# A change to a kernel

A Trainium2 kernel in Tile for eight cores. Each change is traced through the code before it is run; then its result is given, and at the end why.

## The inputs

From the reference program:

~~~python
kernel_name = 'mk_adaln_d1_jaxref_r4_7e2388'
~~~

The reference program's inputs, by name, type and shape, before any split over the cores:

~~~text
L0_attn_query: bfloat16 [4, 2048, 256]
L0_attn_Wq: bfloat16 [256, 256]
L0_attn_Wk: bfloat16 [256, 256]
L0_attn_Wv: bfloat16 [256, 256]
L0_attn_Wo: bfloat16 [256, 256]
L0_attn_lambda_q1: bfloat16 [8]
L0_attn_lambda_k1: bfloat16 [8]
L0_attn_lambda_q2: bfloat16 [8]
L0_attn_lambda_k2: bfloat16 [8]
L0_attn_subln_w: bfloat16 [16]
L0_ffn_weight: bfloat16 [256, 256]
L0_c: bfloat16 [4, 256]
L0_wmod: bfloat16 [256, 1536]
~~~

## The kernel

This version passes the check below. Parts that the changes do not touch are left out, as marked.

~~~python
# ... lines 1 to 3 stand in the diff
from concourse.libnrt import PhysicalAddress, get_dma_mask_from_physical, logical_to_physical_core_id
from concourse.masks import make_identity
F32 = mybir.dt.float32
BF16 = mybir.dt.bfloat16
I16 = mybir.dt.int16
AF = mybir.ActivationFunctionType
ALU = mybir.AluOpType
AX = mybir.AxisListType
LAMBDA_INIT = float(0.8 - 0.6 * np.exp(-0.3 * 12))
EPS = 1e-5
QSCALE = float(8 ** -0.5 * 128.0 * np.log2(np.e))
# ... lines 15 to 23 left out
def kernel(tc, ins, outs):
    nc = tc.nc
    out = outs[0]
    xq = ins["L0_attn_query"]
    pid = nc.partition_id()
    half = pid % 2
    with (
        tc.tile_pool(name="const", bufs=1) as cp,
# ... lines 32 to 40 stand in the diff
        wmod_v = ins["L0_wmod"][:, :].rearrange("(o p) f -> p o f", p=128)
        cT = cp.tile([128, 2], BF16, name="cT")
        lamv = cp.tile([128, 4, 8], BF16, name="lamv")
        subrow = cp.tile([128, 16], BF16, name="subrow")
        def load_x(hx, j):
            src_off = half * 1024 if hx == 0 else (1 - half) * 1024
            xv = xq[0, bass.ds(src_off, 1024), :].rearrange("(p t) e -> p t e", p=128)
            nc.sync.dma_start(out=x_t[hx][:, 4 * j:4 * j + 4, :], in_=xv[:, 4 * j:4 * j + 4, :])
        def load_w(name, eng):
            t = cp.tile([128, 2, 256], BF16, name="n_" + name)
            eng.dma_start(out=t[:], in_=ins[name][:, :].rearrange("(o p) e -> p o e", p=128))
            return t
# ... lines 53 to 62 stand in the diff
        for j, nm in enumerate(("q1", "k1", "q2", "k2")):
            nc.sync.dma_start(out=lamv[:, j, :],
                              in_=ins["L0_attn_lambda_" + nm][:].partition_broadcast(128))
        nc.sync.dma_start(out=subrow[:], in_=ins["L0_attn_subln_w"][:].partition_broadcast(128))
        nc.sync.dma_start(out=wmod[:, :, 512:1536], in_=wmod_v[:, :, 512:1536])
        wo_n = load_w("L0_attn_Wo", nc.sync)
        wf_n = load_w("L0_ffn_weight", nc.sync)
        ident = cp.tile([128, 128], BF16, name="ident")
        epsb = cp.tile([128, 1], F32, name="epsb")
        nc.gpsimd.memset(epsb[:], EPS)
        make_identity(nc, ident[:])
        mask4 = cp.tile([128, 4], F32, name="mask4")
        v_t = [cp.tile([128, 4, 16, 32], BF16, name=f"v{sc}") for sc in range(4)]
        v0_t = [cp.tile([128, 4, 16, 32], BF16, name=f"w{sc}") for sc in range(4)]
        ones = cp.tile([128, 128], F32, name="ones")
        def v_pads(sc):
            for vt, one in ((v_t[sc], 1.0), (v0_t[sc], C0)):
                nc.gpsimd.memset(vt[:].bitcast(F32)[:, :, :, 8:16], 0.0)
                nc.gpsimd.memset(vt[:, :, :, 16:17], one)
        mod = cp.tile([128, 12], F32, name="mod")
        opc = cp.tile([128, 4], F32, name="opc")
        silu = cp.tile([128, 2], BF16, name="silu")
        kT = [cp.tile([128, 2, 512], BF16, name=f"kT{sc}") for sc in range(4)]
        qm = [cp.tile([128, 2, 4, 512], BF16, name=f"qm{t}") for t in range(2)]
# ... lines 87 to 99 stand in the diff
                                     rhs=silu[:, o:o + 1], start=(o == 0), stop=(o == 1))
            nc.vector.tensor_copy(mod[:, j0:j1], pmod[:, j0:j1])
        def transpose_w(src, pt):
            for o in range(2):
                for e in range(2):
                    nc.tensor.transpose(pt[:, 256 * e + 128 * o:256 * e + 128 * o + 128],
                                        src[:, o, 128 * e:128 * e + 128], ident[:])
        def bn(sc, ts):
            if sc not in lnb:
                lnb[sc] = wp.tile([128, 4, 2], F32, name="mv")
            for t in ts:
                st = wp.tile([128, 6], F32, name="st")
                nc.vector.bn_stats(out=st[:], in_=x_t[sc // 2][:, (sc % 2) * 4 + t, :])
                nc.vector.bn_aggr(out=lnb[sc][:, t, :], in_=st[:])
        def ln_scal(mv):
            rs = wp.tile([128, 4], F32, name="rs")
            rstd_of(rs[:], mv[:, :, 1], 1.0)
            nmr = wp.tile([128, 4], F32, name="nmr")
            nc.vector.scalar_tensor_tensor(out=nmr[:], in0=mv[:, :, 0], scalar=-1.0, in1=rs[:],
                                           op0=ALU.mult, op1=ALU.mult)
            return rs, nmr
        def ln_norm(sc, engs):
            rs, nmr = ln_scal(lnb.pop(sc))
            xh = wp.tile([128, 4, 256], BF16, name="xh")
            for t in range(4):
                engs[t].tensor_scalar(out=xh[:, t, :], in0=x_t[sc // 2][:, (sc % 2) * 4 + t, :],
# ... lines 126 to 139 stand in the diff
                                     scale=opc[:, k + e:k + e + 1])
            else:
                nc.vector.tensor_scalar(out=dst, in0=px, scalar1=opc[:, k + e:k + e + 1],
                                        scalar2=mod[:, 3 * k + e:3 * k + e + 1], op0=ALU.mult, op1=ALU.add)
        def proj(dst, w, sc, f):
            for e in range(2):
                nc.tensor.matmul(dst, lhsT=w[:, 256 * e + 128 * f:256 * e + 128 * f + 128], rhs=xTs[sc][:, e, :],
                                 start=(e == 0), stop=(e == 1))
        def v_mm(pv, sc, tp):
            for t in range(2):
                for e in range(2):
                    nc.tensor.matmul(pv[:, 256 * t:256 * t + 256],
                                     lhsT=xTs[sc][:, e, 128 * (2 * tp + t):128 * (2 * tp + t) + 128],
                                     rhs=wvT[:, 256 * e:256 * e + 256], start=(e == 0), stop=(e == 1))
            return v_t[sc][:, 2 * tp:2 * tp + 2, :, 0:16], pv[:].rearrange("p (t h d) -> p t h d", t=2, d=16)
        def v0_of(sc):
            nc.gpsimd.tensor_scalar(out=v0_t[sc][:, :, :, 0:16], in0=v_t[sc][:, :, :, 0:16],
                                    scalar1=C0, scalar2=0.0, op0=ALU.mult, op1=ALU.add)
        def mask_q(eng, tch, c, i):
            eng.tensor_scalar(out=qm[tch][:, c, i, :], in0=qts[(tch, c)][:], scalar1=mask4[:, i:i + 1],
                              scalar2=0.0, op0=ALU.mult, op1=ALU.add)
        cf = cp.tile([128, 2], F32, name="cf")
        sg = cp.tile([128, 2], F32, name="sg")
        wkT = cp.tile([128, 512], BF16, name="wkT")
        wqT = cp.tile([128, 512], BF16, name="wqT")
        wvT = cp.tile([128, 512], BF16, name="wvT")
        pool_ops, vec_ops = nc.gpsimd, nc.vector
# ... lines 167 to 213 stand in the diff
                pk = bank("pk")
                proj(pk[:], wkT, sc, 0)
                nc.vector.tensor_copy(kT[sc][:, 0, :], pk[:])
            return [tr, k0] + v_items(sc)
        def v_items(sc):
            def vv(tp):
                pv = bank("pv")
                nc.vector.tensor_copy(*v_mm(pv, sc, tp))
                if tp == 1:
                    v0_of(sc)
            return [lambda: vv(0), lambda: vv(1)]
        def k1(sc):
            pk = bank("pk")
            proj(pk[:], wkT, sc, 1)
            nc.vector.tensor_copy(kT[sc][:, 1, :], pk[:])
        def q_item(tch, c):
            pq = bank("pq")
            proj(pq[:], wqT, tch, c)
            qts[(tch, c)] = wp.tile([128, 512], BF16, name="qt", bufs=4)
            nc.vector.tensor_copy(qts[(tch, c)][:], pq[:])
# ... lines 234 to 240 stand in the diff
        subs = cp.tile([128, 1], F32, name="subs")
        wabs = cp.tile([128, 2, 256], F32, name="wabs")
        wsum = cp.tile([128, 1], F32, name="wsum")
        wsc = cp.tile([128, 1], F32, name="wsc")
        hsc = cp.tile([128, 2], F32, name="hsc")
        gsc = cp.tile([128, 2], F32, name="gsc")
        tpos = cp.tile([128, 2, 256], BF16, name="tpos")
        tneg = cp.tile([128, 2, 256], BF16, name="tneg")
        def w_lam():
            lp = cp.tile([128, 2, 8], F32, name="lp")
            ls = cp.tile([128, 2], F32, name="ls")
            nc.vector.tensor_mul(lp[:, 0, :], lamv[:, 0, :], lamv[:, 1, :])
            nc.vector.tensor_mul(lp[:, 1, :], lamv[:, 2, :], lamv[:, 3, :])
            nc.vector.tensor_reduce(out=ls[:], in_=lp[:], op=ALU.add, axis=AX.X)
            nc.scalar.activation(ls[:], ls[:], AF.Exp)
# ... lines 256 to 262 stand in the diff
                g, ab = gate[:, k:k + 2], g_abs[:, k:k + 2]
                nc.vector.scalar_tensor_tensor(out=ab, in0=mod[:, j:j + 2], scalar=-1.0, in1=mod[:, j:j + 2],
                                               op0=ALU.mult, op1=ALU.max)
                nc.vector.tensor_scalar(out=g, in0=mod[:, j:j + 2], scalar1=0.0, scalar2=2.0,
                                        op0=ALU.is_ge, op1=ALU.mult)
            nc.vector.tensor_scalar_max(g_abs[:], g_abs[:], 0.25)
            nc.vector.scalar_tensor_tensor(out=gate[:], in0=gate[:], scalar=-1.0, in1=g_abs[:],
                                           op0=ALU.add, op1=ALU.mult)
        def w_sub():
            sel = cp.tile([128, 16], F32, name="sel")
            nc.vector.tensor_reduce(out=sel[:], in_=ident[:].rearrange("p (j d) -> p d j", d=16),
                                    op=ALU.add, axis=AX.X)
            nc.vector.tensor_mul(sel[:], sel[:], subrow[:])
            nc.vector.tensor_reduce(out=subs[:], in_=sel[:], op=ALU.add, axis=AX.X)
            nc.vector.tensor_scalar_mul(subs[:], subs[:], 1.0 - LAMBDA_INIT)
        def w_o1():
            for o in range(2):
                nc.vector.tensor_scalar_mul(wo_s[:, o, :], wo_n[:, o, :], gate[:, o:o + 1])
        def w_o2():
            pt = bank("pt", "d", BF16)
            transpose_w(wo_s, pt)
            nc.vector.tensor_scalar_mul(woT[:].rearrange("p e f -> p (e f)"), pt[:, 0:512], subs[:, 0:1])
        def w_f1():
            nc.vector.scalar_tensor_tensor(out=wabs[:], in0=wf_n[:], scalar=-1.0, in1=wf_n[:],
                                           op0=ALU.mult, op1=ALU.max)
        def w_f2():
            nc.vector.tensor_reduce(out=wsum[:], in_=wabs[:], op=ALU.add, axis=AX.XY)
        def w_f3():
            pws = bank("pws")
            nc.tensor.matmul(pws[:, 0:1], lhsT=ones[:], rhs=wsum[:], start=True, stop=True)
            nc.vector.tensor_scalar(out=wsc[:], in0=pws[:, 0:1], scalar1=1.0 / 65536.0, scalar2=EPS,
                                    op0=ALU.mult, op1=ALU.max)
# ... lines 295 to 297 left out
        def w_f4():
            nc.vector.tensor_scalar(out=tpos[:], in0=wf_n[:], scalar1=hsc[:, 0:1], scalar2=None, op0=ALU.is_gt)
            nc.vector.tensor_scalar(out=tneg[:], in0=wf_n[:], scalar1=hsc[:, 1:2], scalar2=None, op0=ALU.is_lt)
        def w_f5():
            nc.vector.tensor_sub(tpos[:], tpos[:], tneg[:])
        def w_f6():
            for o in range(2):
                nc.vector.tensor_scalar_mul(tpos[:, o, :], tpos[:, o, :], gsc[:, o:o + 1])
        def w_f7():
            pt = bank("pt", "d", BF16)
            transpose_w(tpos, pt)
            nc.vector.tensor_copy(wfT[:].rearrange("p e f -> p (e f)"), pt[:, 0:512])
        def masks2(tch, c, i):
            mask_q(vec_ops, tch, c, i)
            mask_q(vec_ops, tch, c, i + 1)
        yt = [cp.tile([128, 4, 256], BF16, name=f"y{t}") for t in range(2)]
        x2 = cp.tile([128, 4, 256], F32, name="x2")
# ... lines 315 to 321 stand in the diff
            ut = wp.tile([128, 16, 32], F32, name="ut", bufs=3)
            nc.vector.transpose(out=ut[:].rearrange("p b d -> p (b d)"), in_=av[:])
            rec = recs[tch][:, 4 * c + i, :]
            def scaled(k):
                un = wp.tile([128, 16, 16], F32, name=f"un{k}")
                nc.vector.tensor_mul(un[:], ut[:, :, 0:16],
                                     pair["rec"].unsqueeze(2).to_broadcast([128, 16, 16]))
                pair[k] = un
            def even():
                nc.vector.reciprocal(out=rec, in_=ut[:, :, 16])
                pair["rec"] = rec
                scaled(0)
            def odd():
                nc.vector.reciprocal(out=rec, in_=ut[:, :, 16])
                rl = wp.tile([128, 16], F32, name="rl")
                nc.vector.tensor_scalar_mul(rl[:], rec, nlam[:, 0:1])
                pair["rec"] = rl[:]
                scaled(1)
            def odd2():
                at = wp.tile([128, 16, 16], F32, name="at")
                nc.vector.tensor_add(at[:], pair[0][:], pair[1][:])
                pair["at"] = at
            def odd3():
                sq = wp.tile([128, 16, 16], F32, name="sq", bufs=1)
                nc.vector.tensor_mul(sq[:], pair["at"][:], pair["at"][:])
                ms = wp.tile([128, 16], F32, name="ms")
                nc.vector.tensor_reduce(out=ms[:], in_=sq[:], op=ALU.add, axis=AX.X)
                pair["ms"] = ms
            def odd4():
                rstd_of(pair["ms"][:], pair["ms"][:], 1.0 / 16.0)
            def odd5():
                nc.vector.tensor_mul(an[:, c, :, i // 2, :], pair["at"][:],
                                     pair["ms"][:].unsqueeze(2).to_broadcast([128, 16, 16]))
            def odd6():
                nc.vector.transpose(out=aT[:, c, :], in_=an[:, c].rearrange("p b i d -> p (b i d)"))
            urgent.extend([even] if i % 2 == 0 else [odd, odd2, odd3, odd4, odd5] + ([odd6] if i == 3 else []))
        def epi_items(tch):
            mv = {}
            def po(t):
                p = bank("po")
                for k in range(2):
                    for e in range(2):
                        nc.tensor.matmul(p[:, 256 * k:256 * k + 256],
                                         lhsT=aT[:, e, 128 * (t + k):128 * (t + k) + 128], rhs=woT[:, e, :],
                                         start=(e == 0), stop=(e == 1))
                nc.vector.tensor_tensor(out=x2[:, t:t + 2, :], in0=p[:].rearrange("p (t f) -> p t f", t=2),
                                        in1=x_t[0][:, 4 * tch + t:4 * tch + t + 2, :], op=ALU.add)
            def stats(t):
                if t == 0:
                    mv["mv"] = wp.tile([128, 4, 2], F32, name="mv")
                st = wp.tile([128, 6], F32, name="st")
                nc.vector.bn_stats(out=st[:], in_=x2[:, t, :])
                nc.vector.bn_aggr(out=mv["mv"][:, t, :], in_=st[:])
            def scal():
                mv["rs"], mv["nmr"] = ln_scal(mv["mv"])
                mv["xh"] = wp.tile([128, 4, 256], BF16, name="xh")
            def norm(t):
                nc.vector.tensor_scalar(out=mv["xh"][:, t, :], in0=x2[:, t, :],
                                        scalar1=mv["rs"][:, t:t + 1], scalar2=mv["nmr"][:, t:t + 1],
# ... lines 381 to 387 stand in the diff
            def pf(t):
                p = bank("pf")
                for k in range(2):
                    for e in range(2):
                        nc.tensor.matmul(p[:, 256 * k:256 * k + 256],
                                         lhsT=mv["xT"][:, e, 128 * (t + k):128 * (t + k) + 128], rhs=wfT[:, e, :],
# ... lines 394 to 407 stand in the diff
            def early():
                for t in range(4):
                    nc.tensor.matmul(accs[t], lhsT=ident[:], rhs=x_t[0][:, 4 * tch + t, :], start=True, stop=False)
                    part(t, 0, False, False)
            def late():
                for t in range(4):
                    part(t, 1, False, True)
                xh = wp.tile([128, 4, 256], BF16, name="xh")
                xT = wp.tile([128, 2, 512], BF16, name="xT", bufs=1)
                mv = wp.tile([128, 4, 2], F32, name="mv")
                rs = wp.tile([128, 4], F32, name="rs")
                nmr = wp.tile([128, 4], F32, name="nmr")
                def a(t):
                    st = wp.tile([128, 6], F32, name="st")
                    nc.vector.bn_stats(out=st[:], in_=accs[t])
                    nc.vector.bn_aggr(out=mv[:, t, :], in_=st[:])
                    rstd_of(rs[:, t:t + 1], mv[:, t, 1:2], 1.0)
                def b(t):
                    nc.vector.scalar_tensor_tensor(out=nmr[:, t:t + 1], in0=mv[:, t, 0:1], scalar=-1.0,
# ... lines 427 to 440 stand in the diff
                def d(t):
                    nc.scalar.copy(yt[tch][:, t, :], accs[t])
                for k in range(7):
                    for fn, lag in ((a, 0), (b, 1), (c, 2), (d, 3)):
                        if 0 <= k - lag < 4:
# ... lines 446 to 485 stand in the diff
        dve_t = {}
        avs = {}
        left = {}
        ready = {}
        def s_mm(dst, tch, c, i, s, r):
            nc.tensor.matmul(dst, lhsT=kT[s // 4][32 * r:32 * r + 32, c, 128 * (s % 4):128 * (s % 4) + 128],
# ... lines 492 to 498 stand in the diff
        def act_exp(n, sp):
            m = len(steps[n][3])
            et = ep.tile([128, 3, 512], BF16, name="et")
            nc.scalar.activation(et[:, 0:m, :], sp[:, 0:m, :], AF.Exp, scale=EXP_SCALE)
            ex[n] = et
        def dve_scores(n):
            tch, c, i, items, dv = steps[n]
            sd = bank("sd")
# ... lines 507 to 515 stand in the diff
            if k == 0:
                return False
            fi = dp.tile([128, 2, 512], I16, name="fi", bufs=2)
            nc.vector.tensor_scalar(out=fi[:], in0=ti[:], scalar1=0x7F, scalar2=0x3F80,
# ... lines 520 to 611 stand in the diff
        order.__exit__(None, None, None)
        send(1)
~~~

## The check

Each version is built for the chip and then run in the instruction-level simulator with its race detector on. The run must end, and the outputs must be finite and agree with the reference within bounds. A version can fail by a data race, a semaphore race, a deadlock, NaN or inf, wrong values, a read of memory that it has not written, or a refusal by the build. The simulator fills memory that was never written with NaN and refuses most reads of bytes that still belong to an earlier tile. Tile gives a tile its slot at its first write; tiles of one tag take their slots in the order in which the code first writes them, while other ready work may be reordered; a deadlock over slots is found when the kernel is built. The race detector takes semaphore waits and drains, with what follows from them, as order. Queue order serves between TensorE's matmuls and transposes, except in the row-tile case below; on another engine it does not order a compute instruction's write after an earlier compute instruction's read, whatever the distance. It also counts as data races, when nothing orders them, two engines on one PSUM bank and 32-partition quadrant, reads included; two matmuls from different row tiles of one tiling mode into one bank and quadrant; and two Pool instructions in which different Q7 cores both read or both write the same 16 partitions, the cores being counted from each operand's start partition. A wait on an engine's compute instruction covers its earlier compute instructions. Most reads of SBUF or PSUM bytes last written under another tensor's name are refused, padding included.

## Change 1, to the kernel above

~~~diff
--- before.py
+++ after.py
@@ -1,3 +1,5 @@
+import contextlib
+from collections import deque
 import numpy as np
 import concourse.bass as bass
 from concourse import mybir
@@ -32,9 +34,9 @@
         tc.tile_pool(name="work", bufs=2) as wp,
         tc.tile_pool(name="epool", bufs=8) as ep,
         tc.tile_pool(name="dpool", bufs=4) as dp,
-        tc.tile_pool(name="ps_s", bufs=2, space=bass.MemoryType.PSUM) as ps_s,
-        tc.tile_pool(name="ps_a", bufs=1, space=bass.MemoryType.PSUM) as ps_a,
+        contextlib.ExitStack() as stack,
     ):
+        PSUM = bass.MemoryType.PSUM
         nc.scalar.preload_act_table_set("natural_log_exp_and_others")
         x_t = [cp.tile([128, 8, 256], BF16, name=f"x{hx}") for hx in range(2)]
         wmod = cp.tile([128, 2, 1536], BF16, name="wmod")
@@ -53,10 +55,10 @@
         nc.scalar.dma_start(out=cT[:], in_=ins["L0_c"][0, :].rearrange("(o p) -> p o", p=128),
                             allow_slow_non_contiguous=True)
         wk_n = load_w("L0_attn_Wk", nc.scalar)
+        nc.scalar.dma_start(out=wmod[:, :, 0:512], in_=wmod_v[:, :, 0:512])
         load_x(0, 0)
-        nc.scalar.dma_start(out=wmod[:, :, 0:512], in_=wmod_v[:, :, 0:512])
-        wq_n = load_w("L0_attn_Wq", nc.scalar)
-        wv_n = load_w("L0_attn_Wv", nc.scalar)
+        wq_n = load_w("L0_attn_Wq", nc.sync)
+        wv_n = load_w("L0_attn_Wv", nc.sync)
         load_x(0, 1)
         load_x(1, 0)
         load_x(1, 1)
@@ -87,13 +89,13 @@
         xTs = [cp.tile([128, 2, 512], BF16, name=f"xT{sc}") for sc in range(4)]
         qts = {}
         lnb = {}
+        ps = {}
         def bank(name, tag="d", dt=F32):
-            return ps_a.tile([128, 512 if dt == F32 else 1024], dt, name=name, tag=tag)
+            return ps["a"].tile([128, 512 if dt == F32 else 1024], dt, name=name, tag=tag)
         def rstd_of(dst, src, scale):
             nc.scalar.activation(dst, src, AF.Ln, bias=epsb[:, 0:1], scale=scale)
             nc.scalar.activation(dst, dst, AF.Exp, scale=-0.5)
-        def mod_part(j0, j1, tag):
-            pmod = bank("pmod", tag)
+        def mod_part(j0, j1, pmod):
             for j in range(j0, j1):
                 for o in range(2):
                     nc.tensor.matmul(pmod[:, j:j + 1], lhsT=wmod[:, o, 128 * j:128 * j + 128],
@@ -126,14 +128,11 @@
                                       scalar1=rs[:, t:t + 1], scalar2=nmr[:, t:t + 1],
                                       op0=ALU.mult, op1=ALU.add)
             lnb[sc] = xh
-        def x_tr(sc, tag):
-            px = bank("px", tag, BF16)
+        def x_tr(sc, px0, px1):
             xh = lnb.pop(sc)
-            for t in range(4):
-                for e in range(2):
-                    nc.tensor.transpose(px[:, 512 * e + 128 * t:512 * e + 128 * t + 128],
-                                        xh[:, t, 128 * e:128 * e + 128], ident[:])
-            return px
+            for e, px in ((0, px0), (1, px1)):
+                for t in range(4):
+                    nc.tensor.transpose(px[:, 128 * t:128 * t + 128], xh[:, t, 128 * e:128 * e + 128], ident[:])
         def x_affine(dst, px, e, k, on_act):
             if on_act:
                 nc.scalar.activation(dst, px, AF.Identity, bias=mod[:, 3 * k + e:3 * k + e + 1],
@@ -167,47 +166,57 @@
         ET = mybir.EngineType
         order = tc.manual_schedule(engines={ET.PE, ET.Activation, ET.DVE, ET.Pool})
         order.__enter__()
-        nc.vector.tensor_copy(cf[:], cT[:])
-        nc.scalar.activation(sg[:], cf[:], AF.Exp, scale=-1.0)
-        nc.vector.tensor_scalar_add(sg[:], sg[:], 1.0)
-        nc.vector.reciprocal(out=sg[:], in_=sg[:])
-        nc.vector.tensor_mul(silu[:], sg[:], cf[:])
-        ptk = bank("ptk", "d", BF16)
-        transpose_w(wk_n, ptk)
-        nc.scalar.copy(wkT[:], ptk[:, 0:512])
-        nc.vector.tensor_reduce(
-            out=mask4[:], in_=ident[:].rearrange("p (r i d) -> p i r d", r=4, i=4),
-            op=ALU.add, axis=AX.XY)
-        nc.vector.tensor_scalar_mul(mask4[:], mask4[:], QSCALE)
-        bn(0, range(4))
-        mod_part(0, 4, "a")
-        nc.vector.tensor_scalar_add(opc[:, 0:2], mod[:, 2:4], 1.0)
-        ptq = bank("ptq", "d", BF16)
-        transpose_w(wq_n, ptq)
-        ln_norm(0, (vec_ops, vec_ops, pool_ops, vec_ops))
-        nc.scalar.copy(wqT[:], ptq[:, 0:512])
-        px0 = x_tr(0, "a")
-        x_affine(xTs[0][:, 0, :], px0[:, 0:512], 0, 0, False)
-        x_affine(xTs[0][:, 1, :], px0[:, 512:1024], 1, 0, True)
-        pkq = ps_s.tile([128, 3, 512], F32, name="pkq", tag="s")
-        proj(pkq[:, 0, :], wkT, 0, 0)
-        proj(pkq[:, 1, :], wqT, 0, 0)
-        ptv = bank("ptv", "d", BF16)
-        transpose_w(wv_n, ptv)
-        nc.scalar.copy(kT[0][:, 0, :], pkq[:, 0, :])
-        nc.vector.tensor_scalar_mul(qm[0][:, 0, 0, :], pkq[:, 1, :], mask4[:, 0:1])
-        nc.scalar.copy(wvT[:], ptv[:, 0:512])
-        qts[(0, 0)] = wp.tile([128, 512], BF16, name="qt", bufs=4)
-        nc.vector.tensor_copy(qts[(0, 0)][:], pkq[:, 1, :])
-        v_pads(0)
-        for sc in range(1, 4):
-            v_pads(sc)
-        nc.gpsimd.memset(ones[:], 1.0)
-        every = cp.tile([128, 8, 1024], BF16, name="every")
-        nc.gpsimd.memset(every[:].bitcast(F32), 0.0)
+        with tc.tile_pool(name="ps_p", bufs=1, space=PSUM) as pp:
+            def pbank(name, dt=BF16):
+                return pp.tile([128, 1024 if dt == BF16 else 512], dt, name=name)
+            ptk, ptq, ptv = pbank("ptk"), pbank("ptq"), pbank("ptv")
+            pmod = pbank("pmod0", F32)
+            px0, px1 = pbank("px0"), pbank("px1")
+            pk, pq = pbank("pk0", F32), pbank("pq0", F32)
+            nc.vector.tensor_copy(cf[:], cT[:])
+            nc.scalar.activation(sg[:], cf[:], AF.Exp, scale=-1.0)
+            nc.vector.tensor_scalar_add(sg[:], sg[:], 1.0)
+            nc.vector.reciprocal(out=sg[:], in_=sg[:])
+            nc.vector.tensor_mul(silu[:], sg[:], cf[:])
+            nc.vector.tensor_reduce(
+                out=mask4[:], in_=ident[:].rearrange("p (r i d) -> p i r d", r=4, i=4),
+                op=ALU.add, axis=AX.XY)
+            nc.vector.tensor_scalar_mul(mask4[:], mask4[:], QSCALE)
+            transpose_w(wk_n, ptk)
+            nc.scalar.copy(wkT[:], ptk[:, 0:512])
+            mod_part(0, 4, pmod)
+            bn(0, range(4))
+            transpose_w(wq_n, ptq)
+            ln_norm(0, (vec_ops, vec_ops, pool_ops, vec_ops))
+            nc.vector.tensor_scalar_add(opc[:, 0:2], mod[:, 2:4], 1.0)
+            nc.scalar.copy(wqT[:], ptq[:, 0:512])
+            x_tr(0, px0, px1)
+            x_affine(xTs[0][:, 0, :], px0[:, 0:512], 0, 0, False)
+            x_affine(xTs[0][:, 1, :], px1[:, 0:512], 1, 0, True)
+            proj(pk[:], wkT, 0, 0)
+            proj(pq[:], wqT, 0, 0)
+            nc.scalar.copy(kT[0][:, 0, :], pk[:])
+            bn(1, range(2))
+            nc.vector.tensor_scalar_mul(qm[0][:, 0, 0, :], pq[:], mask4[:, 0:1])
+            transpose_w(wv_n, ptv)
+            nc.scalar.copy(wvT[:], ptv[:, 0:512])
+            qts[(0, 0)] = wp.tile([128, 512], BF16, name="qt", bufs=4)
+            nc.vector.tensor_copy(qts[(0, 0)][:], pq[:])
+            v_pads(0)
+            bn(1, range(2, 4))
+            ln_norm(1, (pool_ops, pool_ops, pool_ops, pool_ops))
+            for sc in range(1, 4):
+                v_pads(sc)
+            nc.gpsimd.memset(ones[:], 1.0)
+            every = cp.tile([128, 8, 1024], BF16, name="every")
+            nc.gpsimd.memset(every[:].bitcast(F32), 0.0)
+        ps["a"] = stack.enter_context(tc.tile_pool(name="ps_a", bufs=1, space=PSUM, reuse_waits="tile"))
+        ps_s = tc.tile_pool(name="ps_s", bufs=2, space=PSUM, reuse_waits="tile")
+        ps["s"] = ps_s.__enter__()
         def prep_items(sc):
             def tr():
-                px = x_tr(sc, "d")
+                px = bank("px", "d", BF16)
+                x_tr(sc, px[:, 0:512], px[:, 512:1024])
                 for e in range(2):
                     x_affine(xTs[sc][:, e, :], px[:, 512 * e:512 * e + 512], e, 0, False)
             def k0():
@@ -234,7 +243,6 @@
         gate = cp.tile([128, 4], F32, name="gate")
         g_abs = cp.tile([128, 4], F32, name="g_abs")
         nlam = cp.tile([128, 1], F32, name="nlam")
-        woT0 = cp.tile([128, 512], BF16, name="woT0")
         woT = cp.tile([128, 2, 256], BF16, name="woT")
         wfT = cp.tile([128, 2, 256], BF16, name="wfT")
         wo_s = cp.tile([128, 2, 256], BF16, name="wo_s")
@@ -256,7 +264,7 @@
             nc.vector.tensor_sub(nlam[:], ls[:, 1:2], ls[:, 0:1])
             nc.vector.tensor_scalar_add(nlam[:], nlam[:], -LAMBDA_INIT)
         def w_mod():
-            mod_part(4, 12, "d")
+            mod_part(4, 12, bank("pmod"))
             nc.vector.tensor_scalar_add(opc[:, 2:4], mod[:, 8:10], 1.0)
         def w_gate():
             for k, j in ((0, 4), (2, 10)):
@@ -315,7 +323,6 @@
         an = cp.tile([128, 2, 16, 2, 16], BF16, name="an")
         aT = cp.tile([128, 2, 512], BF16, name="aT")
         recs = [cp.tile([128, 8, 16], F32, name=f"recs{t}") for t in range(2)]
-        from collections import deque
         urgent, bg = deque(), deque()
         pair = {}
         def finish_group(tch, c, i, av):
@@ -381,7 +388,8 @@
                                         op0=ALU.mult, op1=ALU.add)
             def tr():
                 lnb["x2"] = mv["xh"]
-                px = x_tr("x2", "d")
+                px = bank("px", "d", BF16)
+                x_tr("x2", px[:, 0:512], px[:, 512:1024])
                 mv["xT"] = wp.tile([128, 2, 512], BF16, name="xT", bufs=1)
                 for e in range(2):
                     x_affine(mv["xT"][:, e, :], px[:, 512 * e:512 * e + 512], e, 2, False)
@@ -394,14 +402,12 @@
                                          start=(e == 0), stop=(e == 1))
                 nc.vector.tensor_tensor(out=yt[tch][:, t:t + 2, :], in0=p[:].rearrange("p (t f) -> p t f", t=2),
                                         in1=x2[:, t:t + 2, :], op=ALU.add)
-            return ([lambda: po(0), lambda: po(2)] + [lambda t=t: stats(t) for t in range(4)] + [scal]
-                    + [lambda t=t: (norm(t), norm(t + 1)) for t in (0, 2)]
-                    + [tr, lambda: pf(0), lambda: pf(2)])
-        def epi_last(tch):
-            acc = ps_s.tile([128, 3, 512], F32, name="acc", tag="s")
-            acc2 = ps_s.tile([128, 3, 512], F32, name="acc2", tag="s")
-            accs = [acc[:, 0, 0:256], acc[:, 1, 0:256], acc[:, 2, 0:256], acc2[:, 0, 0:256]]
-            pxs = [acc2[:, 1, :].bitcast(BF16), acc2[:, 2, :].bitcast(BF16)]
+            return ([(2, lambda: po(0)), (1, lambda: po(2))] + [(0, lambda t=t: stats(t)) for t in range(4)]
+                    + [(0, scal)] + [(0, lambda t=t: (norm(t), norm(t + 1))) for t in (0, 2)]
+                    + [(1, tr), (1, lambda: pf(0)), (1, lambda: pf(2))])
+        def epi_last(tch, pt):
+            accs = [pt.tile([128, 512], F32, name=f"acc{t}")[:, 0:256] for t in range(4)]
+            pxs = [pt.tile([128, 1024], BF16, name=f"pxl{t}") for t in range(2)]
             def part(t, e, start, stop):
                 nc.tensor.matmul(accs[t], lhsT=aT[:, e, 128 * t:128 * t + 128], rhs=woT[:, e, :],
                                  start=start, stop=stop)
@@ -427,14 +433,14 @@
                                                    in1=rs[:, t:t + 1], op0=ALU.mult, op1=ALU.mult)
                     nc.scalar.activation(xh[:, t, :], accs[t], AF.Identity, bias=nmr[:, t:t + 1],
                                          scale=rs[:, t:t + 1])
+                    if t >= 2:
+                        pxs.append(bank("pxl", "da"[t - 2], BF16))
                     for e in range(2):
-                        nc.tensor.transpose(pxs[t // 2][:, 512 * (t % 2) + 128 * e:512 * (t % 2) + 128 * e + 128],
+                        nc.tensor.transpose(pxs[t][:, 128 * e:128 * e + 128],
                                             xh[:, t, 128 * e:128 * e + 128], ident[:])
                 def c(t):
                     for e in range(2):
-                        x_affine(xT[:, e, 128 * t:128 * t + 128],
-                                 pxs[t // 2][:, 512 * (t % 2) + 128 * e:512 * (t % 2) + 128 * e + 128],
-                                 e, 2, False)
+                        x_affine(xT[:, e, 128 * t:128 * t + 128], pxs[t][:, 128 * e:128 * e + 128], e, 2, False)
                     for e in range(2):
                         nc.tensor.matmul(accs[t], lhsT=xT[:, e, 128 * t:128 * t + 128], rhs=wfT[:, e, :],
                                          start=False, stop=(e == 1), skip_group_check=True)
@@ -446,40 +452,55 @@
                             fn(k - lag)
             return early, late
         def send(tch):
-            with tc.collective(replica_groups=[list(range(8))], shared_outs=[every[:]], sems=1,
+            halves = range(2)
+            with tc.collective(replica_groups=[list(range(8))], shared_outs=[every[:]], sems=2,
                                alternate_barrier_sems=True) as cc:
-                (recv,) = cc.sems
                 for arm in tc.SwitchCoreId([ET.Pool]):
                     rank = arm.logical % 8
-                    odd = arm.node_id_4 & 1
-                    phys = [logical_to_physical_core_id(arm.logical - rank + r, odd, trn_type="TRN2")
+                    phys = [logical_to_physical_core_id(arm.logical - rank + r, arm.node_id_4 & 1, trn_type="TRN2")
                             for r in range(8)]
                     masks = [get_dma_mask_from_physical(phys[r], phys[0]) for r in range(8)]
                     if rank:
                         pa = PhysicalAddress.from_phys(phys[0], node_id=arm.node_id_4)
-                        cc.remote_dma(every[:, rank, :], yt[tch][:].rearrange("p t f -> p (t f)"),
-                                      remote_sem=recv, pid=pa.pnc, routing_id=pa.rid,
-                                      dma_engine_mask=masks[rank])
+                        for h in halves:
+                            cc.remote_dma(every[:, rank, 512 * h:512 * h + 512],
+                                          yt[tch][:, 2 * h:2 * h + 2, :].rearrange("p t f -> p (t f)"),
+                                          remote_sem=cc.sems[h], pid=pa.pnc, routing_id=pa.rid,
+                                          dma_engine_mask=masks[rank])
                     else:
-                        cc.wait_entry_barrier(synchronizes=[every[:]])
-                        cc.wait_inc(recv, sum(m.bit_count() for m in masks[1:]), acquire=[every[:]])
-            ov = out[:, :, :].rearrange("b (h p t) f -> p b h t f", h=2, p=128)
-            for b in range(4):
-                for hh in range(2):
-                    src = (yt[tch][:] if b + hh == 0 else
-                           every[:, 2 * b + hh, :].rearrange("p (t f) -> p t f", t=4))
-                    nc.sync.dma_start(out=ov[:, b, hh, 4 * tch:4 * tch + 4, :], in_=src)
+                        cc.wait_entry_barrier(synchronizes=[])
+                        for h in halves:
+                            cc.wait_inc(cc.sems[h], sum(m.bit_count() for m in masks[1:]),
+                                        acquire=[every[:, 1:8, 512 * h:512 * h + 512]])
+            ov = out[:, :, :].rearrange("b (h p t) f -> p (b h) t f", h=2, p=128)
+            for h in halves:
+                t0 = 4 * tch + 2 * h
+                nc.sync.dma_start(out=ov[:, 0, t0:t0 + 2, :], in_=yt[tch][:, 2 * h:2 * h + 2, :])
+                nc.sync.dma_start(out=ov[:, 1:8, t0:t0 + 2, :],
+                                  in_=every[:, 1:8, 512 * h:512 * h + 512].rearrange("p r (t f) -> p r t f", t=2))
         steps = []
         first = [(s, r) for s in range(16) for r in range(4)]
         for j in range(0, 64, 3):
             steps.append((0, 0, 0, first[j:j + 3], None))
         n_first = len(steps)
+        wide = {(0, 0, 1), (0, 0, 2), (1, 0, 0), (1, 0, 1)}
         for tch in range(2):
             for c in range(2):
                 for i in range(4):
-                    if (tch, c, i) != (0, 0, 0):
-                        for s in range(16):
-                            steps.append((tch, c, i, [(s, r) for r in range(4) if r != i], (s, i)))
+                    key = (tch, c, i)
+                    if key == (0, 0, 0):
+                        continue
+                    if key in wide:
+                        dve = [(s, i) for s in range(16) if s not in (3, 7, 11)]
+                        act = [(s, r) for s in range(16) for r in range(4) if (s, r) not in dve]
+                        free = {3, 7, 11, 15}
+                    else:
+                        last = key == (1, 1, 3)
+                        dve = [(s, (s + 1) % 4 if last and s >= 10 else i) for s in range(16)]
+                        act = [(s, r) for s in range(16) for r in range(4) if (s, r) not in dve]
+                        free = set()
+                    for k in range(len(act) // 3):
+                        steps.append((tch, c, i, act[3 * k:3 * k + 3], None if k in free else dve.pop(0)))
         n_steps = len(steps)
         LAG = 6
         ex = {}
@@ -492,7 +513,7 @@
                              rhs=qm[tch][32 * r:32 * r + 32, c, i, :], start=True, stop=True)
         def act_scores(n):
             tch, c, i, items, dv = steps[n]
-            sp = ps_s.tile([128, 3, 512], F32, name="sp", tag="s")
+            sp = ps["s"].tile([128, 3, 512], F32, name="sp", tag="s")
             for k, (s, r) in enumerate(items):
                 s_mm(sp[:, k, :], tch, c, i, s, r)
             return sp
@@ -507,9 +528,11 @@
             s_mm(sd[:], tch, c, i, *dv)
             return sd
         def dve_exp(n, sd):
-            k = (n - n_first) % 2
+            k = dve_t["n"] % 2
+            dve_t["n"] += 1
             if k == 0:
                 dve_t["t"] = dp.tile([128, 2, 512], I16, name="ti", bufs=2)
+                dve_t["first"] = n
             ti = dve_t["t"]
             nc.vector.tensor_scalar(out=ti[:, k, :], in0=sd[:], scalar1=T_BIAS, scalar2=0.0,
                                     op0=ALU.add, op1=ALU.max)
@@ -520,92 +543,132 @@
                                     op0=ALU.bitwise_and, op1=ALU.bitwise_or)
             gi = dp.tile([128, 2, 512], I16, name="gi")
             qq = dp.tile([128, 2, 512], BF16, name="qq")
-            eng = nc.vector if n == n_steps - 1 else nc.gpsimd
-            if n == n_steps - 1:
+            on_dve = n >= n_steps - 5 or n <= dve_t["pool_busy"]
+            def square(eng):
                 eng.tensor_tensor(out=qq[:], in0=ti[:].bitcast(BF16), in1=fi[:].bitcast(BF16), op=ALU.mult)
+            if on_dve:
+                square(nc.vector)
             nc.vector.tensor_scalar(out=gi[:], in0=ti[:], scalar1=0x7F80, scalar2=None, op0=ALU.bitwise_and)
-            if n != n_steps - 1:
-                eng.tensor_tensor(out=qq[:], in0=ti[:].bitcast(BF16), in1=fi[:].bitcast(BF16), op=ALU.mult)
-            for d in range(2):
-                dve_t[n - 1 + d] = (gi[:, d, :].bitcast(BF16), qq[:, d, :])
+            if not on_dve:
+                square(nc.gpsimd)
+            for d, m in enumerate((dve_t["first"], n)):
+                dve_t[m] = (gi[:, d, :].bitcast(BF16), qq[:, d, :])
             return True
-        def do_av(n):
-            tch, c, i, items, dv = steps[n]
-            key = (tch, c, i)
+        dve_t.update(n=0, pool_busy=-1)
+        def av_mm(n, s, r, lhs, rhs, more=False):
+            tch, c, i = key = steps[n][0:3]
             if key not in avs:
                 avs[key] = bank("av", "a")
-                left[key] = 64
-                ready[key] = set()
-            av, et = avs[key], ex.pop(n)
-            def mm(s, r, lhs, rhs, start, stop):
-                nc.tensor.matmul(av[32 * r:32 * r + 32, :],
-                                 lhsT=lhs[s // 4][:, s % 4, (16 * c + 4 * r + i) // 2, :],
-                                 rhs=rhs, start=start, stop=stop)
-            for k, (s, r) in enumerate(items):
-                mm(s, r, v_t, et[:, k, :], s == 0, s == 15)
-            left[key] -= len(items)
-            if dv is not None:
+                left[key] = [16] * 4
+            first = left[key][r] == 16 and not more
+            if not more:
+                left[key][r] -= 1
+            stop = left[key][r] == 0 and (more or lhs is v_t)
+            nc.tensor.matmul(avs[key][32 * r:32 * r + 32, :],
+                             lhsT=lhs[s // 4][:, s % 4, (16 * c + 4 * r + i) // 2, :],
+                             rhs=rhs, start=first, stop=stop)
+        def av_act(n):
+            for k, (s, r) in enumerate(steps[n][3]):
+                av_mm(n, s, r, v_t, ex[n][:, k, :])
+            del ex[n]
+        def av_dve(n):
+            if steps[n][4] is not None:
                 g, qv = dve_t.pop(n)
-                mm(*dv, v0_t, g, dv[0] == 0, False)
-                mm(*dv, v_t, qv, False, dv[0] == 15)
-                left[key] -= 1
-            if left[key] == 0:
-                finish_group(tch, c, i, av)
-                if (tch, c, i) == (0, 1, 3):
+                av_mm(n, *steps[n][4], v0_t, g)
+                av_mm(n, *steps[n][4], v_t, qv, True)
+        def av_done(n):
+            key = steps[n][0:3]
+            if left[key] == [0] * 4:
+                left[key] = None
+                finish_group(*key, avs[key])
+                if key == (0, 1, 3):
                     bg.extend(epi_items(0))
-                    bg.append(lambda: send(0))
+                    bg.append((0, send0))
+        def send0():
+            dve_t["pool_busy"] = now[0] + 8
+            send(0)
+        now = [0]
         P, V = pool_ops, vec_ops
-        slot = {
-            0: v_items(0)[0:1],
-            1: v_items(0)[1:2] + [lambda: bn(1, range(2))],
-            2: [lambda: bn(1, range(2, 4)), lambda: ln_norm(1, (P, P, P, P))],
-            15: [lambda: mask_q(P, 0, 0, 1), lambda: k1(0)],
-            16: [lambda: mask_q(P, 0, 0, 2), lambda: k1(1)],
-            17: [lambda: mask_q(P, 0, 0, 3), lambda: k1(2)],
-            18: [lambda: k1(3)],
-            19: [lambda: q_item(0, 1)],
-            20: [lambda: q_item(1, 0)],
-            21: [lambda: q_item(1, 1)],
-        }
-        for sc in range(1, 4):
-            for k, it in enumerate(prep_items(sc)):
-                slot.setdefault(3 + 4 * (sc - 1) + k, []).append(it)
-            if sc < 3:
-                slot[3 + 4 * (sc - 1)].append(lambda sc=sc: bn(sc + 1, range(2)))
-                slot[4 + 4 * (sc - 1)].append(lambda sc=sc: bn(sc + 1, range(2, 4)))
-                slot[5 + 4 * (sc - 1)].append(lambda sc=sc: ln_norm(sc + 1, (P, P, P, P)))
-        bg.append(w_lam)
+        p1, p2, p3 = prep_items(1), prep_items(2), prep_items(3)
+        v0i = v_items(0)
+        def bn_at(sc, t):
+            return lambda: bn(sc, (t,))
+        slot = [
+            [v0i[0]],
+            [v0i[1], bn_at(2, 0)],
+            [p1[0], bn_at(2, 1)],
+            [p1[1], bn_at(2, 2)],
+            [p1[2], bn_at(2, 3), lambda: ln_norm(2, (P, P, P, P))],
+            [p1[3], bn_at(3, 0)],
+            [bn_at(3, 1), bn_at(3, 2), bn_at(3, 3)],
+            [lambda: ln_norm(3, (P, P, P, P))],
+            [p2[0]],
+            [p2[1]],
+            [p2[2]],
+            [p2[3]],
+            [p3[0]],
+            [p3[1]],
+            [p3[2]],
+            [p3[3], lambda: mask_q(V, 0, 0, 1)],
+            [lambda: k1(0), lambda: mask_q(V, 0, 0, 2)],
+            [lambda: k1(1), lambda: mask_q(V, 0, 0, 3)],
+            [lambda: k1(2)],
+            [lambda: k1(3)],
+            [lambda: q_item(0, 1)],
+            [lambda: q_item(1, 0)],
+        ]
+        bg.append((0, w_lam))
+        bg.append((1, lambda: q_item(1, 1)))
         for i in (0, 2):
-            bg.append(lambda i=i: masks2(0, 1, i))
-        bg.extend([w_mod, w_gate, w_sub, w_o1, w_o2, w_f1, w_f2, w_f3, w_f4, w_f5, w_f6, w_f7])
+            bg.append((0, lambda i=i: masks2(0, 1, i)))
+        bg.extend([(1, w_mod), (0, w_gate), (0, w_sub), (0, w_o1), (1, w_o2), (0, w_f1), (0, w_f2), (1, w_f3),
+                   (0, w_f4), (0, w_f5), (0, w_f6), (1, w_f7)])
         for c in range(2):
             for i in (0, 2):
-                bg.append(lambda c=c, i=i: masks2(1, c, i))
-        av_at = {}
+                bg.append((0, lambda c=c, i=i: masks2(1, c, i)))
+        act_at, dve_at = {}, {}
         for n in range(n_steps):
-            av_at.setdefault(n + (2 if n < n_first else LAG), []).append(n)
+            lag = 2 if n < n_first else LAG
+            if steps[n][0:3] == (1, 1, 3):
+                act_at.setdefault(n + max(2, LAG - (n - (n_steps - 16)) // 2), []).append(n)
+            else:
+                act_at.setdefault(n + lag, []).append(n)
+            dve_at.setdefault(n + lag, []).append(n)
+        def avs_of(n):
+            for m in act_at.pop(n, []):
+                av_act(m)
+            for m in dve_at.pop(n, []):
+                av_dve(m)
+                av_done(m)
+        def free_bank(n):
+            return n > n_first and steps[n - 1][4] is None
         for n in range(n_steps):
+            now[0] = n
             sp = act_scores(n)
-            sd = dve_scores(n - 1) if n > n_first else None
+            sd = dve_scores(n - 1) if n > n_first and steps[n - 1][4] is not None else None
             act_exp(n, sp)
             busy = dve_exp(n - 1, sd) if sd is not None else False
-            for m in av_at.pop(n, []):
-                do_av(m)
+            avs_of(n)
             if n < n_first:
-                for fn in slot.pop(n, []):
+                for fn in slot[n]:
                     fn()
-            elif not busy:
-                if urgent:
-                    urgent.popleft()()
-                elif bg:
-                    bg.popleft()()
+                continue
+            if busy:
+                continue
+            if bg and bg[0][0] and not (bg[0][0] == 2 and urgent) and (free_bank(n) or not any(free_bank(m) for m in range(n, min(n + 12, n_steps)))):
+                bg.popleft()[1]()
+            elif urgent:
+                urgent.popleft()()
+            elif bg and not bg[0][0]:
+                bg.popleft()[1]()
+        ps_s.__exit__(None, None, None)
+        pt = stack.enter_context(tc.tile_pool(name="ps_t", bufs=1, space=PSUM, reuse_waits="tile"))
         dve_exp(n_steps - 1, dve_scores(n_steps - 1))
         assert not bg and not urgent
-        early, late = epi_last(1)
+        early, late = epi_last(1, pt)
         early()
-        for n in sorted(av_at):
-            for m in av_at[n]:
-                do_av(m)
+        for n in range(n_steps, n_steps + LAG + 1):
+            avs_of(n)
         while urgent:
             urgent.popleft()()
         late()
~~~

### Trace

1. The hunks, in order.
- Imports `contextlib` and `deque`; the local `deque` import goes.
- The PSUM pools `ps_s` and `ps_a` leave the outer `with`; an `ExitStack` comes in.
- Load order: `wmod[:, :, 0:512]` earlier on scalar, `wq_n` and `wv_n` on sync.
- `bank` takes its pool from `ps["a"]`; `mod_part` and `x_tr` take banks from the caller.
- The prologue gets its own pool `ps_p`; then `ps_a` and `ps_s` open with `reuse_waits="tile"`.
- `woT0` goes. `epi_items` become pairs with a flag.
- `epi_last` uses a new pool `ps_t`, plus `bank("pxl", "d"/"a")`.
- `send`: two halves, two semaphores, `synchronizes=[]`, merged output DMAs.
- The step list has `wide` groups; AV counting is per row group r; slots and lags change.

2. Are the PSUM banks enough? `pbank` makes ptk, ptq, ptv, pmod0, px0, px1, pk0, pq0: eight names of 2 KiB, eight banks. The pool closes before `ps_a` opens. `ps_a` has tags "d" and "a" (2 banks), `ps_s` has 2 × 3 = 6: eight. `ps_s.__exit__` comes before `ps_t`, whose tiles are acc0..3 and pxl0..1: 6 + 2 = 8. Names serve as distinct tags, as in `load_w`. The pools nest last in, first out. It fits.

3. Does each prologue bank have its writer and reader? `transpose_w(wk_n, ptk)` is followed by `nc.scalar.copy(wkT...)`, and likewise ptq and ptv. `x_tr(0, px0, px1)` sends e=0 to px0 and e=1 to px1; DVE reads px0 and ACT reads px1, in different banks. pk0 is read by ACT, pq0 twice by DVE. Later pools overlay these banks, and their first writers depend on those reads. `reuse_waits="tile"` is builder behaviour; nothing printed shows that it loses a wait.

4. LayerNorm tiles: `xh` and `mv` have two slots. xh0 is read by `x_tr(0)` in the prologue; xh1 is written there; xh2 in slot 4; xh3 in slot 7, after `p1[0]` in slot 2 reads xh1. mv2 in slot 1 takes the slot of mv0, whose last reader is in `ln_norm(0)`; mv3 in slot 5 follows `ln_norm(1)`. No slot waits on an instruction that stands later in the code.

5. Are K and V ready in the first group? There are 64 items in 22 steps, and `slot` has 22 entries. kT[1] is needed at item 16, step 5; `p1[1]` is in slot 3. kT[2]: item 32, step 10; slot 9, whose items follow `act_scores(9)`. kT[3]: step 16; slot 13. V with lag 2: s=0 at iteration 2 (slot 0), s=2 at 4 (slot 1), s=4 at 7 (slot 4), s=6 at 10 (slot 5), s=8 at 12 (slot 10), s=10 at 15 (slot 11), s=12 at 18 (slot 14), s=14 at 20 (slot 15). All written earlier. `mask_q(V,0,0,1)` in slot 15 precedes step 22.

6. Step counts: a wide group has 13 DVE items, 51 ACT items, 17 steps, 4 free: 13 pops. An ordinary group has 16, 48 and 16. n_steps = 22 + 4·17 + 11·16 = 266. DVE items: 52 + 176 = 228, even, so the last pair closes at step 265, which has a dv. A pair with a free step between closes by iteration n+3, and `av_dve` comes at n+6, so the `dve_t` keys exist. gi/qq have four slots: a pair made at n+2 is last used near n+7, and the fifth is made near n+10.

7. AV accumulation: `left[key]` is four counters of 16. A dve item decrements once in the v0 matmul; `more=True` gives no second decrement and no start. `stop` holds only for the final v_t matmul. Each r writes its own 32-partition quadrant, so by the Trainium skill's PSUM page one start does not clear another quadrant's bits. In the last group (first step n0=250), ACT lags give iterations n0+6, n0+6+1, n0+7, n0+8, and finally n0+17; the preceding group ended at n0+5. So the single "a" bank is never wanted while the former group is open. The tail loop runs to 272, and the last dve item is at 271.

8. Can `bg` miss a deadline? `w_lam` is popped at iteration 22 and `even` at 23; `q_item(1,1)` waits for the free bank at 26; `masks2(0,1,0)` follows at 28 and `masks2(0,1,2)` at 30. Group (0,1,0) starts at step 72. The 16 further items to the last `masks2(1,...)` compete with about 19 urgent ones before step 136, in more than 50 non-busy iterations. `po(0)` carries flag 2 and waits until `urgent` is empty, hence after `odd6`. It falls on a free iteration at about 152 to 169; the next overwrite of `aT` is near 207. The remaining items end before 266, so the assert holds.

9. The "d" bank: each use is a PE write and a DVE read before the next use in code, free bank or not. Row tiles in `sd` change for s≥10 of the last group, but the DVE read lies between. In `sp` each k has its own bank. No cross-row-tile conflict.

10. `epi_last`: b(2) appends pxs[2] on "d" and b(3) pxs[3] on "a"; c(t) runs one trip later, so the index exists. The last `sd` and `av` have been read by then: the last `dve_exp` and the tail loop of `avs_of`, whose `finish_group` reads `av`, precede `late()`. Each acc has its own bank, so the transposes, which clear the bits of their bank, hit only pxs banks. `start=False` in c(t) therefore still accumulates.

11. `send` counts: each half has its own semaphore, one remote DMA per sender per half, and expects `sum(m.bit_count()...)`, the former count per DMA. The two DMAs of one sender never share a count. Rows 1..7 columns 512h..512h+511 are acquired, and the output DMA reads exactly those. `(b h)` merges since b's stride is twice h's; row r=2b+h as before. yt half 2h..2h+1 maps to t0=4·tch+2h. Peers read their own memset `every`.

12. Does `synchronizes=[]` drop an order? In the second send peers overwrite `every`, which rank 0's first output DMAs read. `shared_outs=[every[:]]` still declares the buffer to the collective, whose entry barrier gates remote writes; the local wait adds only rank 0's own view, and `acquire` covers the reads afterwards. The emission of the ready signal is not printed, so this closes on the declaration rather than on a visible wait.

13. Pool blocked in `send0`: `pool_busy` moves squares to DVE for eight steps. Later Pool squares wait only on the peers' sends, which do not depend on rank 0's squares. No cycle.

14. No fault was followed to a failure. The riskiest access is the peers' second write into `every`; it closes by `shared_outs=[every[:]]`. The forecast is a pass, with a remaining risk of a race there or in the pool reuse.

Verdict before the run: it passes the check (chance of passing: 74 in 100).

### Result

The version passed the check.

## Why change 1 passed

A near version read memory that it had not written, or went out of bounds:

~~~text
concourse.bass_interp.WorkerFailure: Worker process crashed during simulation: 1 (exit code 1), 2 (exit code 1), 3 (exit code 1), 4 (exit code 1), 5 (exit code 1), 6 (exit code 1), 7 (exit code 1), 8 (exit code 1)
Worker 1 raised RuntimeError: Attempt to read data for sbuf tensor aT_330 (id: 83) accessed memory that's uninitialized
(The other workers' errors are in this exception's `raised`, and on stderr.)
~~~

From that version to this one:

~~~diff
--- before.py
+++ after.py
@@ -403,5 +403,5 @@
                 nc.vector.tensor_tensor(out=yt[tch][:, t:t + 2, :], in0=p[:].rearrange("p (t f) -> p t f", t=2),
                                         in1=x2[:, t:t + 2, :], op=ALU.add)
-            return ([(1, lambda: po(0)), (1, lambda: po(2))] + [(0, lambda t=t: stats(t)) for t in range(4)]
+            return ([(2, lambda: po(0)), (1, lambda: po(2))] + [(0, lambda t=t: stats(t)) for t in range(4)]
                     + [(0, scal)] + [(0, lambda t=t: (norm(t), norm(t + 1))) for t in (0, 2)]
                     + [(1, tr), (1, lambda: pf(0)), (1, lambda: pf(2))])
@@ -656,5 +656,5 @@
             if busy:
                 continue
-            if bg and bg[0][0] and (free_bank(n) or not any(free_bank(m) for m in range(n, min(n + 12, n_steps)))):
+            if bg and bg[0][0] and not (bg[0][0] == 2 and urgent) and (free_bank(n) or not any(free_bank(m) for m in range(n, min(n + 12, n_steps)))):
                 bg.popleft()[1]()
             elif urgent:
~~~

The place most easily broken is the first reader of `aT`. `av_done` runs `finish_group(*key, avs[key])`, which traces the transpose of `av` into `ut` and queues the rest as closures on `urgent`; then, for key (0, 1, 3), it runs `bg.extend(epi_items(0))`. `aT[:, c, :]` is written only by `odd6`, the last closure of that group. `po(0)` reads it as `lhsT=aT[:, e, ...]` for both e.

The new dispatcher tries flagged `bg` items before `urgent`. With flag 1, `po(0)` could be popped on a free-bank iteration while `odd6` still waited, so the matmul was traced before the write of its half e=1. Tile derives dependencies from code order, so no wait could repair that. The near version's message says exactly this: `aT_330` "accessed memory that's uninitialized". The two differing lines are the flag `(2, lambda: po(0))` and the test `not (bg[0][0] == 2 and urgent)`, which hold `po(0)` until `urgent` is empty.

`po(2)` may keep flag 1: it stands behind `po(0)` in `bg`, so `odd6` has run by then. The rule comes from the code and the message. The last group is guarded separately: `while urgent` drains before `late()`.

On a chip. No chip run of this version is shown, and a pass in the simulator leaves that open.

The trace in hindsight. The forecast was right, and step 8 decided it: "waits until `urgent` is empty, hence after `odd6`". The near version's run confirms that guard.
Step 7 holds: the lags 6, 6, 5, 5 give n0+6, n0+7, n0+7, n0+8, and the last ACT batch, step n0+15, has lag max(2, 6 − 7) = 2 and lands at n0+17.
Steps 3 and 12 rested on builder behaviour not printed (`reuse_waits="tile"`, the ready signal); the pass settles both for the checker only. Step 13 is false in "Later Pool squares wait only on the peers' sends": `cc.wait_inc` by default executes nothing and holds no engine, and rank 0's later accesses to the acquired parts of `every` wait for the counts. Its conclusion, no cycle, stands.

To carry over. When a dispatcher is changed to let flagged background work overtake a queue of pending closures, check that each flagged item's inputs are written by closures already run, since Tile orders only by the traced code.
